# A change to a kernel

A Trainium2 kernel in raw Bass. Each change is traced through the code before it is run; then its result is given, and at the end why.

## The inputs

From the reference program:

~~~python
kernel_name = 'mk_conv_preact_d1_conv_nchw64_bc1bca'
_drawn_inputs = setup_inputs
def setup_inputs(seed: int = 0):
    np.random.seed(seed)
    _w = jnp.asarray
    def _rec_inputs():
        import jax
        import jax.numpy as jnp
        _gk = jax.random.key(seed)
        x = -7.109e-05 + 0.9999 * jax.random.normal(jax.random.fold_in(_gk, 1), (16, 64, 256, 256), jnp.float32)
        return x
    x = _rec_inputs()
    def _L0_conv_setup():
        import jax, jax.numpy as jnp
        import numpy as np
        EPS = 1e-08
        QMAX = 127.0
        def _act_quant(x):
            xc = jnp.clip(x, -8.0, 8.0)
            s = jnp.maximum(jnp.max(jnp.abs(jax.lax.stop_gradient(xc))), EPS) / QMAX
            x_int = jnp.clip(jnp.round(xc / s), -QMAX, QMAX)
            return xc + jax.lax.stop_gradient(x_int * s - xc)
        def _weight_quant(w):
            s = jnp.maximum(jnp.mean(jnp.abs(w), axis=(1, 2, 3), keepdims=True), EPS)
            w_q = jnp.clip(jnp.round(w / s), -1.0, 1.0)
            return w + jax.lax.stop_gradient(w_q * s - w)
        key = jax.random.key(seed)
        k1, k2 = jax.random.split(key)
        x = jax.random.normal(k1, (16, 64, 256, 256), dtype=jnp.float32)
        w = jax.random.normal(k2, (64, 64, 1, 1), dtype=jnp.float32) * np.sqrt(2.0 / 64.0)
        return {'x': x, 'weight': w}
    _L0_conv_all = _L0_conv_setup()
    _L0_conv_in = {k: v for k, v in _L0_conv_all.items() if k in ('weight', )}
    del _L0_conv_all
    return {
        "x": x,
        "L0_conv_weight": _L0_conv_in["weight"],
    }
def setup_inputs(seed=0):
    import zlib
    import numpy as np
    out = dict(_drawn_inputs(seed))
    spreads = {}
    factors = {}
    for name, (base, spread) in spreads.items():
        noise = np.random.default_rng([zlib.crc32(name.encode()), seed]).standard_normal(out[name].shape)
        drawn = base * np.exp(spread * noise) if base else spread * noise
        out[name] = jnp.asarray(drawn.astype(out[name].dtype))
    for name, factor in factors.items():
        out[name] = (out[name] * factor).astype(out[name].dtype)
    return out
~~~

## The kernel

This version passes the check below. Lines that stand in the diff are not repeated here, as marked.

~~~python
from contextlib import ExitStack
import concourse.bass as bass
from concourse import mybir
ALU = mybir.AluOpType
ACT = mybir.ActivationFunctionType
AX_X = mybir.AxisListType.X
F32 = mybir.dt.float32
# ... lines 8 to 43 stand in the diff
            return ctx.enter_context(nc.sbuf_tensor(name, shape, dt))
# ... lines 45 to 97 stand in the diff
        maxed = sem("maxed")
# ... lines 99 to 106 stand in the diff
        peak_spread = sem("peak_spread")
# ... lines 108 to 212 stand in the diff
        def _(dve):
            steps = [0]
            def then(instruction):
                steps[0] += 1
# ... lines 217 to 274 stand in the diff
            nc.vector.tensor_scalar(peak[:, 1:2], peak[:, 0:1], QUANT_EPS * QUANT_EPS, None,
                                    ALU.max).then_inc(peak_kept, 1)
            dve.wait_ge(amax_guess, 1)
            then(nc.vector.reciprocal(amax[:, 1:2], amax[:, 0:1]))
            then(nc.vector.tensor_tensor(amax[:, 2:3], amax[:, 1:2], peak_ps, ALU.mult))
# ... lines 280 to 314 stand in the diff
        @block.tensor
# ... lines 316 to 359 stand in the diff
_OUTS = [((16, 64, 256, 256), 'float32')]
def kernel(**inputs):
    import numpy as _np
    import concourse.bacc as _bacc
    from concourse import mybir as _mybir
    from concourse.bass_utils import run_bass_kernel_spmd as _run
    nc = _bacc.Bacc("TRN2", target_bir_lowering=False, num_devices=1)
    arrays, args = {}, []
    for name in _INS:
        a = _np.ascontiguousarray(inputs[name])
        arrays[f"in_{name}_dram"] = a
        args.append(nc.dram_tensor(f"in_{name}_dram", a.shape, _mybir.dt.from_np(a.dtype), kind="ExternalInput").ap())
    for i, (shape, dtype) in enumerate(_OUTS):
        dt = _mybir.dt.from_np(_np.dtype(dtype))
        args.append(nc.dram_tensor(f"out_{i}_dram", shape, dt, kind="ExternalOutput").ap())
    preact_quant_conv_kernel(nc, *args)
    r = _run(nc, [arrays], core_ids=[0])
    return r.results[0]["out_0_dram"]
~~~

## The check

Each version is built for the chip and then run in the instruction-level simulator with its race detector on. The run must end, and the outputs must be finite and agree with the reference within bounds. A version can fail by a data race, a semaphore race, a deadlock, NaN or inf, wrong values, a read of memory that it has not written, or a refusal by the build. The simulator fills memory that was never written with NaN and refuses most reads of bytes that still belong to an earlier tile. The race detector takes semaphore waits and drains, with what follows from them, as order. Queue order serves between TensorE's matmuls and transposes, except in the row-tile case below; on another engine it does not order a compute instruction's write after an earlier compute instruction's read, whatever the distance. It also counts as data races, when nothing orders them, two engines on one PSUM bank and 32-partition quadrant, reads included; two matmuls from different row tiles of one tiling mode into one bank and quadrant; and two Pool instructions in which different Q7 cores both read or both write the same 16 partitions, the cores being counted from each operand's start partition. A wait on an engine's compute instruction covers its earlier compute instructions. Most reads of SBUF or PSUM bytes last written under another tensor's name are refused, padding included.

## Change 1, to the kernel above

~~~diff
--- before.py
+++ after.py
@@ -8,36 +8,49 @@
 BF16 = mybir.dt.bfloat16
 P = 128
 COLS = 4096
-SLOTS = 8
+HALF = COLS // 2
+KEPT = 4
+RING1 = 7
+RING2 = 8
+SLOTS = RING1 + KEPT
+TURN = 2 * RING1
 BANK = 512
-HALF = COLS // 2
+R = 8
 GROUPS_NORM = 32
 GN_EPS = 1e-5
 QUANT_EPS = 1e-8
 QMAX = 127.0
 CLIP = 8.0
 ROUND = 1.5 * 2**23
-RELOAD_LAG = 3
-PAIRED = 1088
+LAG = 3
+SUM_DVE = BANK
 def preact_quant_conv_kernel(nc: bass.Bass, x: bass.AP, weight: bass.AP, out: bass.AP):
     B, C, H, W = x.shape
     PIX = H * W
     CO = weight.shape[0]
-    assert CO == C and 2 * C == P and P % C == 0
-    group_size = (C // GROUPS_NORM) * PIX
-    GP = group_size // COLS
-    GC = P // GP
-    CHUNKS = B * C * PIX // (P * COLS)
-    TURNS = CHUNKS // SLOTS
+    assert CO == C and 2 * C == P
+    CH_G = C // GROUPS_NORM
+    group_size = CH_G * PIX
+    Q = P // R
+    CLASSES = R // CH_G
+    GP = P // CLASSES
+    CHUNKS = B * C // R
     TILES = B * C // P
     TC = PIX // COLS
-    CH_G = C // GROUPS_NORM
-    KC = P // (CH_G * GC)
-    assert GP == 32 and GC == 4 and CHUNKS == TILES * KC == TILES * TC and TC % SLOTS == 0
-    x_flat = x.rearrange("b c h w -> (b c h w)")
-    x_groups = x_flat.rearrange("(k p f) -> k p f", p=P, f=COLS)
-    x_rows = x_flat.rearrange("(t p c f) -> t c p f", t=TILES, p=P, f=COLS)
-    out_rows = out.rearrange("b c h w -> (b c h w)").rearrange("(t p c f) -> t c p f", t=TILES, p=P, f=COLS)
+    SHORT = (PIX - KEPT * COLS) // Q
+    TURNS = (CHUNKS - TC) // TURN
+    SHIFT = (-(CHUNKS - RING1)) % RING1
+    EARLY = SLOTS + KEPT
+    assert PIX // Q == COLS and TC * R == P and TILES * TC == CHUNKS
+    assert TC + TURNS * TURN == CHUNKS and TURNS == 2 * KEPT and EARLY < TC and TC == 2 * RING2
+    def sum_split(cols):
+        by_pe = {COLS: 5 * BANK, SHORT: 4 * BANK}[cols]
+        return by_pe, cols - by_pe - SUM_DVE
+    x_2d = x.rearrange("b c h w -> (b c) (h w)")
+    x_first = x_2d[0:P, KEPT * COLS:PIX].rearrange("(k r) (q f) -> k q r f", r=R, q=Q)
+    x_groups = x_2d.rearrange("(k r) (q f) -> k q r f", r=R, q=Q)
+    x_rows = x_2d.rearrange("(t p) (c f) -> t c p f", p=P, f=COLS)
+    out_rows = out.rearrange("b c h w -> (b c) (h w)").rearrange("(t p) (c f) -> t c p f", p=P, f=COLS)
     w_rows = weight.rearrange("o i a b -> o (i a b)")
     with ExitStack() as ctx:
         def sb(name, shape, dt=F32):
@@ -45,53 +58,78 @@
         def sem(name):
             return ctx.enter_context(nc.semaphore(name))
         ring = sb("ring", [P, SLOTS, COLS])
-        levels = sb("levels", [P, 2, COLS])
-        rounded = sb("rounded", [P, 2, COLS], BF16)
-        clipped = sb("clipped", [P, 2, COLS], BF16)
-        act_junk = [levels[:, 0, b * HALF:b * HALF + COLS - 2 * PAIRED] for b in range(2)]
-        dve_junk = [levels[:, 1, b * HALF:b * HALF + PAIRED] for b in range(2)]
-        act_sums = sb("act_sums", [P, SLOTS])
-        dve_sums = sb("dve_sums", [P, SLOTS])
+        halves = ring[:, :, :].rearrange("p s (h f) -> p (s h) f", h=2)
+        levels = sb("levels", [P, 2, HALF])
+        ints = sb("ints", [P, 2, HALF], BF16)
+        kept_squares = levels[:, 0, :]
+        act_junk = [ints[:, 0, b * 1024:(b + 1) * 1024] for b in range(2)]
+        dve_junk = [ints[:, 1, b * SUM_DVE:(b + 1) * SUM_DVE] for b in range(2)]
+        pair_junk = ints[:, 1, :]
+        act_sums = sb("act_sums", [P, 2])
+        dve_sums = sb("dve_sums", [P, 2])
+        kept_sums = sb("kept_sums", [P, KEPT])
+        kept_sq_sums = sb("kept_sq_sums", [P, 2 * KEPT])
+        kept_sq_maxs = sb("kept_sq_maxs", [P, 2 * KEPT])
+        kept_row = sb("kept_row", [P, 4])
+        kept_table = sb("kept_table", [P, TC])
         group_stats = sb("group_stats", [P, 2, CHUNKS])
         square_sums = sb("square_sums", [P, CHUNKS])
         square_maxs = sb("square_maxs", [P, CHUNKS])
-        var_eps = sb("var_eps", [P, CHUNKS])
-        std = sb("std", [P, CHUNKS])
-        work = sb("work", [P, 2, CHUNKS])
         largest = sb("largest", [P, 1])
         peak = sb("peak", [1, 2])
         amax = sb("amax", [P, 8])
+        row_stats = sb("row_stats", [P, 2, TILES])
         act_affine = sb("act_affine", [P, 2, TILES])
-        tile_affine = sb("tile_affine", [P, TC // SLOTS, 2, 1])
+        tile_affine = sb("tile_affine", [P, 2, 2, 1])
         out_scale = sb("out_scale", [P, 1])
-        w_wide = sb("w_wide", [P, P])
         w_small = sb("w_small", [P, 4])
-        w_below = sb("w_below", [P, P])
-        w_tern = sb("w_tern", [P, P], BF16)
         w_lhsT = sb("w_lhsT", [P, P], BF16)
         ident = sb("ident", [P, P])
-        ident_bf = sb("ident_bf", [P, P], BF16)
         neg_mean_of = sb("neg_mean_of", [P, P])
         ones_row = sb("ones_row", [1, P])
-        pick = clipped[:, :, :].rearrange("p b n -> p (b n)").bitcast(F32)[:, 0:KC * (P + GC * CH_G)]
+        own_chunk = sb("own_chunk", [P, TC])
+        bench, taken = levels[:, 1, :], [0]
+        def small(cols):
+            taken[0] += cols
+            assert taken[0] <= HALF
+            return bench[:, taken[0] - cols:taken[0]]
+        w_wide = small(P)
+        w_below = small(P)
+        w_tern = small(P // 2).bitcast(BF16)
+        ident_bf = small(P // 2).bitcast(BF16)
+        class_at = small(Q * CLASSES)
+        in_class = small(CLASSES)
+        var_eps = small(CHUNKS)
+        std = small(CHUNKS)
+        work = small(2 * CHUNKS).rearrange("p (s n) -> p s n", s=2)
+        by_row = small(2 * CHUNKS).rearrange("p (s t k) -> p s t k", s=2, t=TILES)
+        kept_work = small(TC)
         product = ctx.enter_context(nc.psum_tensor("product", [P, 2, HALF], F32))
         banks = product[:, :, :].rearrange("p h (b n) -> p (h b) n", n=BANK)
-        means_ps = [banks[:, s, 0:1] for s in range(SLOTS)]
-        w_ps = banks[:, SLOTS - 1, 0:P]
-        var_ps = banks[:, 0, 0:CHUNKS]
-        picked_ps = banks[:, 1, 0:2 * TILES].rearrange("p (s t) -> p s t", s=2)
-        row_ps = banks[0:1, 2, 0:P]
-        peak_ps = banks[:, 3, 0:1]
+        parts_ps = [banks[:, b, 0:SUM_DVE] for b in range(2)]
+        means_ps = [banks[:, 2 + b, 0:1] for b in range(2)]
+        w_ps = banks[:, 4, 0:P]
+        var_ps = banks[:, 5, 0:CHUNKS]
+        row_ps = banks[0:1, 6, 0:P]
+        peak_ps = banks[:, 7, 0:1]
         w_cleared = sem("w_cleared")
         w_loaded = sem("w_loaded")
-        zeroed = sem("zeroed")
+        filled = sem("filled")
+        masked = sem("masked")
+        masks_ready = sem("masks_ready")
         consts_ready = sem("consts_ready")
         w_tern_ready = sem("w_tern_ready")
         w_transposed = sem("w_transposed")
         w_lhsT_ready = sem("w_lhsT_ready")
-        loaded = [sem(f"loaded{s}") for s in range(SLOTS)]
+        kept_loaded = [sem(f"kept_loaded{c}") for c in range(KEPT)]
+        kept_summed = sem("kept_summed")
+        kept_means = sem("kept_means")
+        kept_squared = sem("kept_squared")
+        kept_merged = sem("kept_merged")
+        grouped = [sem(f"grouped{s}") for s in range(RING1)]
         act_summed = sem("act_summed")
         dve_summed = sem("dve_summed")
+        part_made = sem("part_made")
         mean_made = sem("mean_made")
         mean_kept = sem("mean_kept")
         squared = sem("squared")
@@ -99,8 +137,6 @@
         var_made = sem("var_made")
         var_kept = sem("var_kept")
         std_guess = sem("std_guess")
-        rstd_kept = sem("rstd_kept")
-        picked = sem("picked")
         rows_maxed = sem("rows_maxed")
         row_turned = sem("row_turned")
         peak_kept = sem("peak_kept")
@@ -108,105 +144,165 @@
         amax_guess = sem("amax_guess")
         quant_ready = sem("quant_ready")
         vec_step = sem("vec_step")
+        loaded = [sem(f"loaded{s}") for s in range(SLOTS)]
         tile_affine_set = sem("tile_affine_set")
         scaled = sem("scaled")
         round_done = sem("round_done")
         clip_done = sem("clip_done")
         multiplied = sem("multiplied")
         combined = sem("combined")
+        kept_stored = [sem(f"kept_stored{c}") for c in range(KEPT)]
         stored = [sem(f"stored{s}") for s in range(SLOTS)]
+        def slot1(i):
+            return (i + SHIFT) % RING1
+        def loads1(i, t):
+            first = [k for k in range(RING1) if slot1(k) == slot1(i)][0]
+            return t * (16 * TURN // RING1) + 16 * ((i - first) // RING1 + 1)
+        def cols1(i):
+            return SHORT if i < TC else COLS
+        def slot2(t, c):
+            if isinstance(t, int) and t == 0 and c < EARLY:
+                return RING1 + c if c < KEPT else c - KEPT
+            return (c - EARLY + TC) % RING2
+        def uses2(t, c):
+            if isinstance(t, int) and t == 0 and c < EARLY:
+                return 1
+            return t * (TC // RING2) + ((c - EARLY) // RING2 + 2)
         block = ctx.enter_context(nc.Block())
         @block.sync
         def _(sp):
+            for c in range(KEPT):
+                sp.dma_start(ring[:, RING1 + c, :], x_rows[0, c]).then_inc(kept_loaded[c], 16)
+            def load1(i, t):
+                s = slot1(i)
+                k = t * TURN + i
+                src = x_first[i] if i < TC else x_groups[k]
+                if i >= RING1:
+                    sp.wait_ge(maxed, t * TURN + (i - RING1 + 1))
+                sp.dma_start(ring[:, s, 0:cols1(i)], src).then_inc(grouped[s], 16)
+            for i in range(TC):
+                load1(i, 0)
+            with sp.Fori(0, TURNS) as t:
+                for i in range(TC, TC + TURN):
+                    load1(i, t)
+            def load2(t, c):
+                s = slot2(t, c)
+                src = x_rows[t, c]
+                sp.dma_start(ring[:, s, :], src).then_inc(loaded[s], 16)
+            for c in range(KEPT, KEPT + RING1):
+                sp.wait_ge(maxed, CHUNKS - RING1 + c - KEPT + 1)
+                load2(0, c)
+            def row_tile(t):
+                static = t if isinstance(t, int) else 2
+                for c in range(TC):
+                    s = slot2(t, c)
+                    sp.wait_ge(combined, t * (2 * TC) + 2 * (c + 1))
+                    done = kept_stored[c] if isinstance(t, int) and t == 0 and c < KEPT else stored[s]
+                    sp.dma_start(out_rows[t, c], ring[:, s, :]).then_inc(done, 16)
+                    n = static * TC + c - LAG
+                    if n < 0 or KEPT + RING2 <= n < EARLY:
+                        continue
+                    m = n + (SLOTS if n < EARLY else RING2)
+                    if m >= CHUNKS:
+                        continue
+                    ahead = m - static * TC
+                    to_t, to_c = t + ahead // TC, ahead % TC
+                    if m < EARLY:
+                        sp.wait_ge(kept_stored[m - SLOTS], 16)
+                    else:
+                        sp.wait_ge(stored[slot2(to_t, to_c)], 16 * (uses2(to_t, to_c) - 1))
+                    load2(to_t, to_c)
+            for t in range(2):
+                row_tile(t)
+            with sp.Fori(2, TILES - 1) as t:
+                row_tile(t)
+            row_tile(TILES - 1)
+            for c in range(KEPT):
+                sp.wait_ge(kept_stored[c], 16)
             for s in range(SLOTS):
-                sp.dma_start(ring[:, s, :], x_groups[s]).then_inc(loaded[s], 16)
-            with sp.Fori(1, TURNS) as turn:
-                for s in range(SLOTS):
-                    sp.wait_ge(maxed, turn * SLOTS + (s - SLOTS + 1))
-                    sp.dma_start(ring[:, s, :], x_groups[turn * SLOTS + s]).then_inc(loaded[s], 16)
-            for s in range(SLOTS):
-                sp.wait_ge(maxed, CHUNKS - SLOTS + s + 1)
-                sp.dma_start(ring[:, s, :], x_rows[0, s]).then_inc(loaded[s], 16)
-            def row_tile(t, first=False, last=False):
-                for c in range(TC):
-                    s = c % SLOTS
-                    sp.wait_ge(combined, t * (2 * TC) + 2 * (c + 1))
-                    sp.dma_start(out_rows[t, c], ring[:, s, :]).then_inc(stored[s], 16)
-                    n = c - RELOAD_LAG + SLOTS
-                    if (first and n < SLOTS) or (last and n >= TC):
-                        continue
-                    s = n % SLOTS
-                    sp.wait_ge(stored[s], t * (16 * TC // SLOTS) + 16 * (n // SLOTS))
-                    src = x_rows[t, n] if n < TC else x_rows[t + 1, n - TC]
-                    sp.dma_start(ring[:, s, :], src).then_inc(loaded[s], 16)
-            row_tile(0, first=True)
-            with sp.Fori(1, TILES - 1) as t:
-                row_tile(t)
-            row_tile(TILES - 1, last=True)
-            for s in range(SLOTS):
-                sp.wait_ge(stored[s], 16 * CHUNKS // SLOTS)
+                last = max(n for n in range(KEPT, CHUNKS) if slot2(n // TC, n % TC) == s)
+                sp.wait_ge(stored[s], 16 * uses2(last // TC, last % TC))
         @block.gpsimd
         def _(pool):
-            pool.memset(w_wide[:, :], 0.0).then_inc(w_cleared, 1)
-            pool.memset(ident[:, :], 0.0).then_inc(zeroed, 1)
-            pool.memset(ident_bf[:, :], 0.0).then_inc(zeroed, 1)
-            pool.memset(pick, 0.0).then_inc(zeroed, 1)
-            pool.wait_ge(zeroed, 3)
-            for m in (ident, ident_bf):
-                pool.affine_select(out=m[:, :], in_=m[:, :], compare_op=ALU.not_equal, fill=1.0, base=0,
+            pool.memset(w_wide, 0.0).then_inc(w_cleared, 1)
+            pool.memset(own_chunk[:, :], 1.0).then_inc(filled, 1)
+            pool.memset(class_at, 1.0).then_inc(filled, 1)
+            pool.memset(ident[:, :], 0.0).then_inc(filled, 1)
+            pool.memset(ident_bf, 0.0).then_inc(filled, 1)
+            pool.wait_ge(filled, 4)
+            per_class = class_at.rearrange("p (q j) -> p q j", j=CLASSES)
+            tables = [(own_chunk[:, :], [[R, TC]], R), (per_class, [[R, Q], [CH_G, CLASSES]], CH_G)]
+            for table, steps, width in tables:
+                pool.affine_select(out=table, in_=table, compare_op=ALU.is_ge, fill=0.0, base=0,
+                                   pattern=[[-a, n] for a, n in steps], channel_multiplier=1).then_inc(masked, 1)
+            pool.wait_ge(masked, 2)
+            for table, steps, width in tables:
+                pool.affine_select(out=table, in_=table, compare_op=ALU.is_ge, fill=0.0, base=width - 1,
+                                   pattern=steps, channel_multiplier=-1).then_inc(masks_ready, 1)
+            for m in (ident[:, :], ident_bf):
+                pool.affine_select(out=m, in_=m, compare_op=ALU.not_equal, fill=1.0, base=0,
                                    pattern=[[-1, P]], channel_multiplier=1).then_inc(consts_ready, 1)
-            step = P + CH_G * GC
-            spots = pick.rearrange("p (k n) -> p k n", n=step)[:, :, 0:CH_G * GC]
-            spots = spots.rearrange("p k (j e) -> p k j e", e=CH_G)
-            pool.affine_select(out=spots, in_=spots, compare_op=ALU.not_equal, fill=1.0, base=0,
-                               pattern=[[0, KC], [-GP, GC], [0, CH_G]], channel_multiplier=1).then_inc(consts_ready, 1)
-        CONSTS = 2 + 1 + 1 + GC
+        CONSTS = 2 + 2
         @block.scalar
         def _(act):
             act.wait_ge(w_cleared, 1)
             for b in range(2):
                 rows = slice(b * C, (b + 1) * C)
                 act.dma_start(w_wide[rows, rows], w_rows).then_inc(w_loaded, 16)
-            def row_sums(s, loads):
-                act.wait_ge(loaded[s], loads)
-                nc.scalar.activation(act_junk[s % 2], ring[:, s, 2 * PAIRED:COLS], ACT.Copy,
-                                     accum_out=act_sums[:, s:s + 1]).then_inc(act_summed, 1)
-            def squares(s, k):
+            def sums(i, t):
+                cols, share = cols1(i), sum_split(cols1(i))[1]
+                act.wait_ge(grouped[slot1(i)], loads1(i, t))
+                nc.scalar.activation(act_junk[i % 2][:, 0:share], ring[:, slot1(i), cols - share:cols], ACT.Copy,
+                                     accum_out=act_sums[:, i % 2:i % 2 + 1]).then_inc(act_summed, 1)
+            def squares(i, t):
+                k = t * TURN + i
+                chunk = ring[:, slot1(i), 0:cols1(i)]
                 act.wait_ge(mean_kept, k + 1)
-                nc.scalar.activation(ring[:, s, :], ring[:, s, :], ACT.Square,
-                                     bias=group_stats[:, 0, bass.ds(k, 1)],
+                nc.scalar.activation(chunk, chunk, ACT.Square, bias=group_stats[:, 0, bass.ds(k, 1)],
                                      accum_out=square_sums[:, bass.ds(k, 1)]).then_inc(squared, 1)
-            row_sums(0, 16)
-            def turn_of_ring(turn, last=False):
-                for s in range(SLOTS):
-                    if s + 1 < SLOTS:
-                        row_sums(s + 1, turn * 16 + 16)
-                    elif not last:
-                        row_sums(0, turn * 16 + 32)
-                    squares(s, turn * SLOTS + s)
-            with act.Fori(0, TURNS - 1) as turn:
-                turn_of_ring(turn)
-            turn_of_ring(TURNS - 1, last=True)
+            def squares_of_kept(t):
+                act.wait_ge(kept_means, 1)
+                nc.scalar.activation(kept_squares, halves[:, bass.ds(t + 2 * RING1, 1), :], ACT.Square,
+                                     bias=kept_row[:, 1:2],
+                                     accum_out=kept_sq_sums[:, bass.ds(t, 1)]).then_inc(kept_squared, 1)
+            def turn(t, last=False):
+                for i in range(TC, TC + TURN):
+                    if not (last and i + 1 == TC + TURN):
+                        sums(i + 1, t)
+                    squares(i, t)
+                    if i == TC + 1:
+                        squares_of_kept(t)
+            sums(0, 0)
+            for i in range(TC):
+                sums(i + 1, 0)
+                squares(i, 0)
+            with act.Fori(0, TURNS - 1) as t:
+                turn(t)
+            turn(TURNS - 1, last=True)
             act.wait_ge(var_kept, 1)
-            nc.scalar.activation(std[:, :], var_eps[:, :], ACT.Sqrt).then_inc(std_guess, 1)
+            nc.scalar.activation(std, var_eps, ACT.Sqrt).then_inc(std_guess, 1)
             act.wait_ge(peak_spread, 1)
             nc.scalar.activation(amax[:, 0:1], peak_ps, ACT.Sqrt).then_inc(amax_guess, 1)
             act.wait_ge(quant_ready, 1)
-            def row_tile(t, first=False):
+            def row_tile(t):
                 for c in range(TC):
-                    h = c // SLOTS
-                    if c % SLOTS == 0:
-                        nc.scalar.activation(tile_affine[:, h, :, :], act_affine[:, :, bass.ds(t, 1)],
+                    a = c // RING2
+                    if c % RING2 == 0:
+                        nc.scalar.activation(tile_affine[:, a, :, :], act_affine[:, :, bass.ds(t, 1)],
                                              ACT.Copy).then_inc(tile_affine_set, 1)
-                        act.wait_ge(tile_affine_set, t * (TC // SLOTS) + (h + 1))
-                    s = c % SLOTS
-                    act.wait_ge(loaded[s], t * (16 * TC // SLOTS) + 16 * (TURNS + c // SLOTS + 1))
-                    if not (first and c < 2):
-                        act.wait_ge(round_done, t * TC + (c - 1))
-                    nc.scalar.activation(levels[:, c % 2, :], ring[:, s, :], ACT.Identity,
-                                         bias=tile_affine[:, h, 1, :],
-                                         scale=tile_affine[:, h, 0, :]).then_inc(scaled, 1)
-            row_tile(0, first=True)
+                        act.wait_ge(tile_affine_set, t * 2 + (a + 1))
+                    s = slot2(t, c)
+                    if isinstance(t, int) and t == 0 and c < KEPT:
+                        act.wait_ge(kept_loaded[c], 16)
+                    else:
+                        act.wait_ge(loaded[s], 16 * uses2(t, c))
+                    for h in range(2):
+                        if not (isinstance(t, int) and t == 0 and c == 0):
+                            act.wait_ge(round_done, t * (2 * TC) + (2 * c + h - 1))
+                        nc.scalar.activation(levels[:, h, :], halves[:, 2 * s + h, :], ACT.Identity,
+                                             bias=tile_affine[:, a, 1, :],
+                                             scale=tile_affine[:, a, 0, :]).then_inc(scaled, 1)
+            row_tile(0)
             with act.Fori(1, TILES) as t:
                 row_tile(t)
         @block.vector
@@ -217,58 +313,100 @@
                 instruction.then_inc(vec_step, 1)
                 dve.wait_ge(vec_step, steps[0])
             nc.vector.memset(ones_row[:, :], 1.0).then_inc(consts_ready, 1)
-            then(nc.vector.memset(neg_mean_of[:, :], 0.0))
-            for g in range(GC):
-                rows = slice(g * GP, (g + 1) * GP)
-                nc.vector.memset(neg_mean_of[rows, rows], -1.0 / group_size).then_inc(consts_ready, 1)
+            dve.wait_ge(masks_ready, 2)
+            then(nc.vector.tensor_reduce(in_class, class_at.rearrange("p (q j) -> p j q", j=CLASSES), AX_X, ALU.add))
+            nc.vector.tensor_scalar(neg_mean_of[:, :].rearrange("p (q j e) -> p q j e", q=Q, j=CLASSES),
+                                    in_class.rearrange("p (q j e) -> p q j e", q=1, e=1)
+                                    .broadcast_to([P, Q, CLASSES, CH_G]),
+                                    -1.0 / group_size, None, ALU.mult).then_inc(consts_ready, 1)
             dve.wait_ge(w_loaded, 32)
-            then(nc.vector.tensor_reduce(w_small[:, 0:1], w_wide[:, :], AX_X, ALU.add,
-                                         apply_absolute_value=True))
+            then(nc.vector.tensor_reduce(w_small[:, 0:1], w_wide, AX_X, ALU.add, apply_absolute_value=True))
             then(nc.vector.tensor_scalar(w_small[:, 1:2], w_small[:, 0:1], 1.0 / C, QUANT_EPS, ALU.mult, ALU.max))
             then(nc.vector.tensor_scalar(w_small[:, 2:3], w_small[:, 1:2], 0.5, None, ALU.mult))
             then(nc.vector.tensor_scalar(w_small[:, 3:4], w_small[:, 1:2], -0.5, None, ALU.mult))
-            then(nc.vector.tensor_scalar(w_below[:, :], w_wide[:, :], w_small[:, 3:4], None, ALU.is_lt))
-            nc.vector.scalar_tensor_tensor(w_tern[:, :], w_wide[:, :], w_small[:, 2:3], w_below[:, :],
+            then(nc.vector.tensor_scalar(w_below, w_wide, w_small[:, 3:4], None, ALU.is_lt))
+            nc.vector.scalar_tensor_tensor(w_tern, w_wide, w_small[:, 2:3], w_below,
                                            ALU.is_gt, ALU.subtract).then_inc(w_tern_ready, 1)
             dve.wait_ge(w_transposed, 1)
             nc.vector.tensor_copy(w_lhsT[:, :], w_ps).then_inc(w_lhsT_ready, 1)
-            def row_sums(s, loads):
-                dve.wait_ge(loaded[s], loads)
-                nc.vector.scalar_tensor_tensor(dve_junk[s % 2], ring[:, s, 0:PAIRED], 0.0, ring[:, s, PAIRED:2 * PAIRED],
-                                               ALU.add, ALU.add,
-                                               accum_out=dve_sums[:, s:s + 1]).then_inc(dve_summed, 1)
-            def keep_mean(s, k):
+            for c in range(KEPT):
+                dve.wait_ge(kept_loaded[c], 16)
+                then(nc.vector.scalar_tensor_tensor(pair_junk, halves[:, 2 * (RING1 + c), :], 0.0,
+                                                    halves[:, 2 * (RING1 + c) + 1, :], ALU.add, ALU.add,
+                                                    accum_out=kept_sums[:, c:c + 1]))
+            then(nc.vector.tensor_reduce(kept_row[:, 0:1], kept_sums[:, :], AX_X, ALU.add))
+            nc.vector.tensor_scalar(kept_table[:, :], own_chunk[:, :], kept_row[:, 0:1], None,
+                                    ALU.mult).then_inc(kept_summed, 1)
+            def sums(i, t):
+                by_pe = sum_split(cols1(i))[0]
+                dve.wait_ge(part_made, t * TURN + (i + 1))
+                nc.vector.scalar_tensor_tensor(dve_junk[i % 2], parts_ps[i % 2], -float(group_size // GP),
+                                               ring[:, slot1(i), by_pe:by_pe + SUM_DVE], ALU.mult, ALU.add,
+                                               accum_out=dve_sums[:, i % 2:i % 2 + 1]).then_inc(dve_summed, 1)
+            def keep_mean(i, t):
+                k = t * TURN + i
                 dve.wait_ge(mean_made, k + 1)
-                nc.vector.tensor_copy(group_stats[:, 0, bass.ds(k, 1)], means_ps[s]).then_inc(mean_kept, 1)
-            def maxima(s, k):
+                nc.vector.tensor_copy(group_stats[:, 0, bass.ds(k, 1)], means_ps[i % 2]).then_inc(mean_kept, 1)
+            def maxima(i, t):
+                k = t * TURN + i
                 dve.wait_ge(squared, k + 1)
-                nc.vector.tensor_reduce(square_maxs[:, bass.ds(k, 1)], ring[:, s, :], AX_X, ALU.max).then_inc(maxed, 1)
-            row_sums(0, 16)
-            row_sums(1, 16)
+                nc.vector.tensor_reduce(square_maxs[:, bass.ds(k, 1)], ring[:, slot1(i), 0:cols1(i)], AX_X,
+                                        ALU.max).then_inc(maxed, 1)
+            def maxima_of_kept(t):
+                dve.wait_ge(kept_squared, t + 1)
+                return nc.vector.tensor_reduce(kept_sq_maxs[:, bass.ds(t, 1)], kept_squares, AX_X, ALU.max)
+            def merge_kept():
+                then(nc.vector.tensor_reduce(kept_row[:, 2:3], kept_sq_sums[:, :], AX_X, ALU.add))
+                nc.vector.scalar_tensor_tensor(square_sums[:, 0:TC], own_chunk[:, :], kept_row[:, 2:3],
+                                               square_sums[:, 0:TC], ALU.mult, ALU.add).then_inc(kept_merged, 1)
+                then(nc.vector.tensor_reduce(kept_row[:, 3:4], kept_sq_maxs[:, :], AX_X, ALU.max))
+                then(nc.vector.scalar_tensor_tensor(square_maxs[:, 0:TC], own_chunk[:, :], kept_row[:, 3:4],
+                                                    square_maxs[:, 0:TC], ALU.mult, ALU.max))
+            def turn(t, last=False):
+                for i in range(TC, TC + TURN):
+                    if not (last and i + 2 >= TC + TURN):
+                        sums(i + 2, t)
+                    if not (last and i + 1 >= TC + TURN):
+                        keep_mean(i + 1, t)
+                    else:
+                        dve.wait_ge(var_made, 1)
+                        nc.vector.tensor_scalar(var_eps, var_ps, -1.0, GN_EPS,
+                                                ALU.mult, ALU.add).then_inc(var_kept, 1)
+                    maxima(i, t)
+                    if i == TC + 1:
+                        if last:
+                            then(maxima_of_kept(t))
+                            merge_kept()
+                        else:
+                            maxima_of_kept(t)
+            sums(0, 0)
+            sums(1, 0)
             keep_mean(0, 0)
-            def turn_of_ring(turn, last=False):
-                for s in range(SLOTS):
-                    k = turn * SLOTS + s
-                    if not (last and s + 2 >= SLOTS):
-                        row_sums((s + 2) % SLOTS, turn * 16 + 16 * (1 + (s + 2) // SLOTS))
-                    if not (last and s + 1 >= SLOTS):
-                        keep_mean((s + 1) % SLOTS, k + 1)
-                    maxima(s, k)
-            with dve.Fori(0, TURNS - 1) as turn:
-                turn_of_ring(turn)
-            turn_of_ring(TURNS - 1, last=True)
+            for i in range(TC):
+                sums(i + 2, 0)
+                keep_mean(i + 1, 0)
+                maxima(i, 0)
+            dve.wait_ge(mean_kept, TC)
+            then(nc.vector.tensor_tensor(kept_work, own_chunk[:, :], group_stats[:, 0, 0:TC], ALU.mult))
+            nc.vector.tensor_reduce(kept_row[:, 1:2], kept_work, AX_X, ALU.add).then_inc(kept_means, 1)
+            with dve.Fori(0, TURNS - 1) as t:
+                turn(t)
+            turn(TURNS - 1, last=True)
             half_rstd = group_stats[:, 1, :]
-            dve.wait_ge(var_made, 1)
-            nc.vector.tensor_scalar(var_eps[:, :], var_ps, -1.0, GN_EPS, ALU.mult, ALU.add).then_inc(var_kept, 1)
             dve.wait_ge(std_guess, 1)
-            then(nc.vector.reciprocal(work[:, 0, :], std[:, :]))
-            then(nc.vector.tensor_tensor(work[:, 1, :], work[:, 0, :], var_eps[:, :], ALU.mult))
-            then(nc.vector.tensor_tensor(work[:, 0, :], work[:, 1, :], std[:, :], ALU.add))
-            nc.vector.reciprocal(half_rstd, work[:, 0, :]).then_inc(rstd_kept, 1)
-            dve.wait_ge(rstd_kept, 1)
+            then(nc.vector.reciprocal(work[:, 0, :], std))
+            then(nc.vector.tensor_tensor(work[:, 1, :], work[:, 0, :], var_eps, ALU.mult))
+            then(nc.vector.tensor_tensor(work[:, 0, :], work[:, 1, :], std, ALU.add))
+            then(nc.vector.reciprocal(half_rstd, work[:, 0, :]))
+            dve.wait_ge(maxed, CHUNKS)
             then(nc.vector.tensor_tensor(work[:, 0, :], square_maxs[:, :], half_rstd, ALU.mult))
             then(nc.vector.tensor_tensor(work[:, 1, :], work[:, 0, :], half_rstd, ALU.mult))
             nc.vector.tensor_reduce(largest[:, :], work[:, 1, :], AX_X, ALU.max).then_inc(rows_maxed, 1)
+            own = own_chunk[:, :].rearrange("p (t k) -> p t k", t=1).broadcast_to([P, TILES, TC])
+            stats = group_stats[:, :, :].rearrange("p s (t k) -> p s t k", k=TC)
+            for i in range(2):
+                then(nc.vector.tensor_tensor(by_row[:, i, :, :], stats[:, i, :, :], own, ALU.mult))
+            then(nc.vector.tensor_reduce(row_stats[:, :, :], by_row, AX_X, ALU.add))
             dve.wait_ge(row_turned, 1)
             then(nc.vector.tensor_reduce(peak[:, 0:1], row_ps, AX_X, ALU.max))
             then(nc.vector.tensor_scalar(peak[:, 0:1], peak[:, 0:1], 4.0, CLIP * CLIP, ALU.mult, ALU.min))
@@ -280,35 +418,32 @@
             then(nc.vector.tensor_tensor(amax[:, 3:4], amax[:, 2:3], amax[:, 0:1], ALU.add))
             then(nc.vector.reciprocal(amax[:, 4:5], amax[:, 3:4]))
             then(nc.vector.tensor_scalar(amax[:, 5:6], amax[:, 4:5], 4.0 * QMAX, None, ALU.mult))
-            dve.wait_ge(picked, 1)
-            then(nc.vector.tensor_scalar(act_affine[:, 0, :], picked_ps[:, 1, :], amax[:, 5:6], None, ALU.mult))
-            then(nc.vector.tensor_tensor(act_affine[:, 1, :], act_affine[:, 0, :], picked_ps[:, 0, :], ALU.mult))
+            then(nc.vector.tensor_scalar(act_affine[:, 0, :], row_stats[:, 1, :], amax[:, 5:6], None, ALU.mult))
+            then(nc.vector.tensor_tensor(act_affine[:, 1, :], act_affine[:, 0, :], row_stats[:, 0, :], ALU.mult))
             nc.vector.tensor_scalar(out_scale[:, :], amax[:, 3:4], 0.5 / QMAX, w_small[:, 1:2],
                                     ALU.mult, ALU.mult).then_inc(quant_ready, 1)
             dve.wait_ge(quant_ready, 1)
-            def quantise(b, k, first=False):
-                dve.wait_ge(scaled, k + 1)
-                nc.vector.tensor_scalar(rounded[:, b, :], levels[:, b, :], ROUND, -ROUND,
+            def quantise(h, u):
+                dve.wait_ge(scaled, u + 1)
+                nc.vector.tensor_scalar(ints[:, h, :], levels[:, h, :], ROUND, -ROUND,
                                         ALU.add, ALU.add).then_inc(round_done, 1)
-                dve.wait_ge(round_done, k + 1)
-                if not first:
-                    dve.wait_ge(multiplied, k * 2 - 2)
-                nc.vector.tensor_scalar(clipped[:, b, :], rounded[:, b, :], QMAX, -QMAX,
+                dve.wait_ge(round_done, u + 1)
+                nc.vector.tensor_scalar(ints[:, h, :], ints[:, h, :], QMAX, -QMAX,
                                         ALU.min, ALU.max).then_inc(clip_done, 1)
-            def combine(s, k):
-                for h in range(2):
-                    cols = slice(h * HALF, (h + 1) * HALF)
-                    dve.wait_ge(multiplied, k * 2 + h + 1)
-                    nc.vector.scalar_tensor_tensor(ring[:, s, cols], product[:, h, :], out_scale[:, :],
-                                                   ring[:, s, cols], ALU.mult, ALU.add).then_inc(combined, 1)
-            quantise(0, 0, first=True)
-            def row_tile(t, first=False, last=False):
+            def combine(s, h, u):
+                dve.wait_ge(multiplied, u + 1)
+                part = halves[:, 2 * s + h, :]
+                nc.vector.scalar_tensor_tensor(part, product[:, h, :], out_scale[:, :], part,
+                                               ALU.mult, ALU.add).then_inc(combined, 1)
+            quantise(0, 0)
+            def row_tile(t, last=False):
                 for c in range(TC):
-                    k = t * TC + c
-                    if not (last and c + 1 == TC):
-                        quantise((c + 1) % 2, k + 1, first=first and c < 1)
-                    combine(c % SLOTS, k)
-            row_tile(0, first=True)
+                    for h in range(2):
+                        u = t * (2 * TC) + (2 * c + h)
+                        if not (last and c + 1 == TC and h == 1):
+                            quantise(1 - h, u + 1)
+                        combine(slot2(t, c), h, u)
+            row_tile(0)
             with dve.Fori(1, TILES - 1) as t:
                 row_tile(t)
             row_tile(TILES - 1, last=True)
@@ -316,44 +451,58 @@
         def _(pe):
             pe.wait_ge(consts_ready, CONSTS)
             pe.wait_ge(w_tern_ready, 1)
-            pe.matmul(w_ps, w_tern[:, :], ident_bf[:, :], start=True, stop=True).then_inc(w_transposed, 1)
-            def mean(s, k):
-                out_col = means_ps[s]
-                pe.wait_ge(act_summed, k + 1)
-                pe.matmul(out_col, neg_mean_of[:, :], act_sums[:, s:s + 1], start=True, stop=False)
-                pe.wait_ge(dve_summed, k + 1)
-                pe.matmul(out_col, neg_mean_of[:, :], dve_sums[:, s:s + 1],
+            pe.matmul(w_ps, w_tern, ident_bf, start=True, stop=True).then_inc(w_transposed, 1)
+            def part(i, t):
+                by_pe = sum_split(cols1(i))[0]
+                pe.wait_ge(grouped[slot1(i)], loads1(i, t))
+                for n in range(by_pe // BANK):
+                    mm = pe.matmul(parts_ps[i % 2], neg_mean_of[:, :], ring[:, slot1(i), n * BANK:(n + 1) * BANK],
+                                   start=(n == 0), stop=(n + 1 == by_pe // BANK))
+                mm.then_inc(part_made, 1)
+            def mean(i, t):
+                pe.wait_ge(dve_summed, t * TURN + (i + 1))
+                pe.matmul(means_ps[i % 2], neg_mean_of[:, :], dve_sums[:, i % 2:i % 2 + 1], start=True, stop=False)
+                if i < TC:
+                    if i == 0:
+                        pe.wait_ge(kept_summed, 1)
+                    pe.matmul(means_ps[i % 2], neg_mean_of[:, :], kept_table[:, i:i + 1], start=False, stop=False)
+                pe.wait_ge(act_summed, t * TURN + (i + 1))
+                pe.matmul(means_ps[i % 2], neg_mean_of[:, :], act_sums[:, i % 2:i % 2 + 1],
                           start=False, stop=True).then_inc(mean_made, 1)
-            with pe.Fori(0, TURNS) as turn:
-                for s in range(SLOTS):
-                    mean(s, turn * SLOTS + s)
+            def turn(t, last=False):
+                for i in range(TC, TC + TURN):
+                    mean(i, t)
+                    if not (last and i + 2 >= TC + TURN):
+                        part(i + 2, t)
+            part(0, 0)
+            part(1, 0)
+            for i in range(TC):
+                mean(i, 0)
+                part(i + 2, 0)
+            with pe.Fori(0, TURNS - 1) as t:
+                turn(t)
+            turn(TURNS - 1, last=True)
+            pe.wait_ge(kept_merged, 1)
             pe.wait_ge(squared, CHUNKS)
             pe.matmul(var_ps, neg_mean_of[:, :], square_sums[:, :], start=True, stop=True).then_inc(var_made, 1)
-            pe.wait_ge(rstd_kept, 1)
-            stats = group_stats[:, :, :].rearrange("p s (t k) -> p s t k", k=KC)
-            for k in range(KC):
-                mm = pe.matmul(picked_ps, pick[:, k * P:(k + 1) * P], stats[:, :, :, k],
-                               start=(k == 0), stop=(k == KC - 1))
-            mm.then_inc(picked, 1)
             pe.wait_ge(rows_maxed, 1)
             pe.matmul(row_ps, largest[:, :], ident[:, :], start=True, stop=True).then_inc(row_turned, 1)
             pe.wait_ge(peak_kept, 1)
             pe.matmul(peak_ps, ones_row[:, :], peak[:, 1:2], start=True, stop=True).then_inc(peak_spread, 1)
             pe.wait_ge(w_lhsT_ready, 1)
             pe.wait_ge(quant_ready, 1)
-            def row_tile(t, first=False):
+            def row_tile(t):
                 for c in range(TC):
-                    k = t * TC + c
-                    pe.wait_ge(clip_done, k + 1)
                     for h in range(2):
-                        if not (first and c == 0):
-                            pe.wait_ge(combined, k * 2 + (h - 1))
+                        u = t * (2 * TC) + (2 * c + h)
+                        pe.wait_ge(clip_done, u + 1)
+                        if not (isinstance(t, int) and t == 0 and c == 0):
+                            pe.wait_ge(combined, u - 1)
                         for n in range(HALF // BANK):
-                            col = h * HALF + n * BANK
                             mm = pe.matmul(product[:, h, n * BANK:(n + 1) * BANK], w_lhsT[:, :],
-                                           clipped[:, c % 2, col:col + BANK], start=True, stop=True)
+                                           ints[:, h, n * BANK:(n + 1) * BANK], start=True, stop=True)
                         mm.then_inc(multiplied, 1)
-            row_tile(0, first=True)
+            row_tile(0)
             with pe.Fori(1, TILES) as t:
                 row_tile(t)
 _INS = ['x', 'L0_conv_weight']
~~~

### Trace

1. The diff, in order.
- Constants: ring of 11 slots (7 for pass 1, 4 kept), R=8, LAG=3. With PIX=65536: Q=16, CLASSES=4, GP=32, CHUNKS=128, TILES=8, TC=16, SHORT=3072, TURN=14, TURNS=8, SHIFT=5, EARLY=15.
- Buffers: `levels` and `ints` become half-chunk pairs; many small tensors become views of `levels[:, 1, :]`. Banks: 0-1 parts, 2-3 means, 4 weights, 5 variance, 6 row, 7 peak.
- Semaphores: `grouped`, `kept_*`, `part_made`, masks; `picked` and `rstd_kept` go.
- SP: new loads and reload schedule. Pool: masks. ACT: kept squares, half-chunk scaling. DVE: matmul-based sums, kept merge, `row_stats`. PE: `part`, kept matmul, no pick matmul.

2. Space. `ring` 180224, `levels` 16384, `ints` 8192: 204800 bytes. The rest: stats and square tables 2048; `kept_*`, `act_sums`, `dve_sums` 176; `largest`, `peak`, `amax`, `row_stats`, `act_affine`, `tile_affine`, `out_scale`, `w_small` 208; `w_lhsT` 256, `ident`, `neg_mean_of`, `ones_row` 1536, `own_chunk` 64. Total 209088, plus under 1 KiB of padding. The Trainium skill's SBUF page leaves about 208 KiB = 212992. It fits. The bench takes 128+128+64+64+64+4+128+128+256+256+16 = 1236 of 2048 columns.

3. Masks. The two selects keep `own_chunk[p,k]` where 0 <= p-8k <= 7 and `class_at` where 0 <= p-8q-2j <= 1. Second selects wait `masked` 2, first ones `filled` 4. DVE waits `masks_ready` 2, then reduces over q. `neg_mean_of` column q*8+j*2+e gets -1/131072 when p shares class j, which matches partition q*8+r of the loads. `consts_ready` totals 2 from Pool and 2 from DVE = CONSTS.

4. Does the source layout load the right data? `x_groups[k]` is [16,8,4096] against a [128,4096] destination: same element order and count, with partitions only in the destination's dim 0. `x_first` skips the 16384 columns that the kept chunks hold. Likewise `halves[:, bass.ds(t + 2 * RING1, 1), :]` is [P,1,2048] against [P,2048]. Whether the builder insists on equal rank is not shown; nothing printed refuses it.

5. Sums. A full chunk: PE 0:2560, DVE 2560:3072, ACT 3072:4096. A short one: 0:2048, 2048:2560, 2560:3072. No gap. `parts_ps` holds -classsum/131072; times -4096 it is classsum/32, and the mean matmul sums 32 equal partitions. The kept term uses row p of chunk p//8, class (p%8)//2, which is right too. `parts_ps` is the only PSUM input of its DVE instruction.

6. Pass-1 loads. Slot (i+5)%7; chunk k waits `maxed` k-6, freeing chunk k-7. Trip t=0, i=16: slot 0, wait 10, `loads1` = 48, the third load after i=2 and 9. A lookahead of i=30 at t gives 32t+80; i=16 at t+1 gives 32t+32+48. Equal. Last: i=29, t=7 is k=127, slot 6.

7. Can double-buffered sums be overwritten early? `act_sums[i%2]`: ACT sums(i+2) follows squares(i), which waited `mean_kept` for i, past PE's read. `dve_sums`: sums(i+2) waits `part_made` i+3, and PE part(i+2) follows mean(i). Bank i%2: part(i+2) follows mean(i)'s wait on `dve_summed` i+1. Means bank: mean(i+2) waits `dve_summed` i+3, and keep_mean(i) stands before sums(i+2) on DVE. Each accumulation group has a bank to itself, so `start=True` harms no other. The junk views follow the same chains.

8. Does this pipeline start? PE part(0), part(1); DVE finishes the kept sums, sums(0), sums(1); PE mean(0) gets `dve_summed` 1, `kept_summed` and ACT's sum; part(2) follows and frees sums(2). The last trips skip part/sums 30 and mean 30 together. At i=29 DVE waits `var_made`, which needs `kept_merged` (i=17 of that turn) and `squared` 128, both independent of maxima(29). No cycle.

9. Kept squares. t=0..7 reads halves 14..21, exactly slots 7..10. ACT waits `kept_means`, which follows DVE's `kept_loaded` waits. Is `kept_squares` rewritten under DVE's reduction? Before trip t+1's write ACT has waited `mean_kept` for chunk i=17 of t+1, issued on DVE after the old reduction; that wait covers it. The merge waits `kept_squared` 8 and its own `then`; PE reads `square_sums` after `kept_merged`. Own-chunk masks add 0 elsewhere, harmless for a maximum of squares.

10. Removed `rstd_kept` and `picked`: `then` now orders `half_rstd`; `maxed` 128 covers all DVE mean copies and maxima. `row_stats[p,:,t]` selects chunk 16t+p//8 at partition p, whose class is that of row p. The affine has its earlier form.

11. Entry to pass 2. The first load2 calls put c=4..10 in slots 0..6 and wait `maxed` 122..128, the last users k=121..127 of slots 0..6. Bench, kept squares and product banks are all consumed before `quant_ready`, which ACT and PE await; ACT's read of `var_eps` reaches it through `std_guess`.

12. Reloads. t=0: n=0..3 gives m=11..14 in slots 7..10 after `kept_stored`. n=4 gives m=15, slot 0, wait 16. n=11 gives m=22, slot 7. n=12..14 are skipped (slots 8..10 retire). t=1,c=2: n=15, m=23, slot 0, wait `stored[0]` 32, stores of c=4 and n=15. Fori static=2: m-32=5..20, the slot formula has period 8 and 16 is a multiple. Last: n=119, m=127, slot 0, uses 14+0+2=16; its wait is 240. Every chunk 4..127 is loaded once; final waits agree, for instance slot 7 with 15 uses.

13. Half-chunk pipeline. ACT unit u waits `round_done` u-1, so unit u-2 has been read from `levels[h]`. DVE overwrites `ints[1-h]` for u+1 after combine(u-1) waited `multiplied` u. In-place clip waits `round_done` u+1. PE unit u waits `combined` u-1, freeing product[h] of u-2. Units 0 and 1 need none. Final unit 255 is clipped once and combined once. `tile_affine` reuse is a tile later, behind `round_done`.

14. Weighing. No ordering, count or arithmetic fault appeared. The riskiest new access is ACT's rewrite of `levels[:, 0, :]` in `squares_of_kept`, closed by `act.wait_ge(mean_kept, k + 1)` in the preceding `squares`. What remains is the builder's view of unequal ranks (step 4) and of bf16 junk outputs beside fp32 accumulators, neither refused by anything printed. The forecast is that the version passes.

Verdict before the run: it passes the check (chance of passing: 81 in 100).

### Result

The version passed the check.

## Why change 1 passed

A near version deadlocked:

~~~text
DeadlockException: Deadlock detected!
simulate(): machine quiescent with 8 timeline(s) still parked — deadlock:
  Core 0: DVE waits for ACT, ACT waits for SP, SP waits for DVE.
  The program has branches, so an instruction said to be still to come may never run.
  Core 0: DVE is stuck at I-2018 (TensorScalarPtr, kernel.py:428): scaled (Sem153) is 44 and must be >= 45. ACT I-1077 (Activation, kernel.py:302) adds 1 on each pass of its loop, and ACT is stuck in that loop at I-1127; 31 more instructions would add to it.
[cut]
~~~

From that version to this one:

~~~diff
--- before.py
+++ after.py
@@ -201,7 +201,7 @@
                     sp.dma_start(out_rows[t, c], ring[:, s, :]).then_inc(done, 16)
                     n = static * TC + c - LAG
-                    if n < 0 or SLOTS <= n < EARLY:
+                    if n < 0 or KEPT + RING2 <= n < EARLY:
                         continue
-                    m = n + (SLOTS if n < SLOTS else RING2)
+                    m = n + (SLOTS if n < EARLY else RING2)
                     if m >= CHUNKS:
                         continue
~~~

The reload schedule could most easily have broken where the ring shrinks from 11 slots to 8. In the passing version `KEPT + RING2 <= n < EARLY` skips only n = 12, 13, 14, whose slots 8, 9, 10 retire. With `m = n + (SLOTS if n < EARLY else RING2)`, n = 4..11 reload m = 15..22 and n = 15 goes on with m = 23, so no chunk is left out.

The near version skipped n = 11 as well, since `SLOTS <= n < EARLY` starts at 11. Its n = 10 loaded m = 21 and its n = 15 loaded m = 23, so chunk 22 was never loaded. That chunk is t = 1, c = 6, slot 7, where ACT waits `loaded[7]` for 32 while one earlier load has given 16.

The message fits: `scaled` is 44, two halves for each of chunks 0..21, and DVE needs 45. DVE calls `quantise` for unit 44 before `combine` for unit 43, so `combined` stands at 43 and SP, by the code, is at its wait for `combined` 44 before storing chunk 21; the part of the message shown does not name that wait. The next load of slot 7, m = 30, comes later in SP's order.

The deciding rule comes from the code: each chunk that ACT awaits must be loaded exactly once, in the slot and count of `slot2` and `uses2`.

On a chip. No chip run of this version is shown, and a pass in the simulator leaves that open.

The trace in hindsight. The forecast was right. Step 12 decided it: it gives n = 11 → m = 22 in slot 7, skips only n = 12..14, and resumes at m = 23. One step is loose: step 8 says the last trips "skip part/sums 30 and mean 30 together". `part` and DVE's `sums` skip 30 and 31, ACT's `sums` skips 30, and on the mean side only `keep_mean(30)` is skipped, since PE's `mean` has no lookahead. The counts still balance. Step 14 names the rewrite of `kept_squares` as the riskiest access, not the ring handover. Step 4's doubt about unequal ranks and step 14's about bf16 junk outputs beside fp32 accumulators are settled for the build and simulator by the pass. No step rested on left-out lines.

To carry over. When a change retires some slots of a ring midway, list the chunk loaded for every freed slot across the switch, and check that no chunk number is missing or repeated and that only the retiring slots are skipped.
